# A change to a kernel

A Trainium2 kernel in raw Bass. Each change is traced through the code before it is run; then its result is given, and at the end why.

## The inputs

The reference program's inputs, by name, type and shape:

~~~text
x: float32 [64, 512, 512]
ctx_1024: float32 [64, 77, 512]
L0_xattn_Wq: float32 [512, 16, 32]
L0_xattn_Wk: float32 [512, 4, 32]
L0_xattn_Wv: float32 [512, 4, 32]
L0_xattn_Wo: float32 [32, 512]
L0_ffn_weight: float32 [512, 512]
L0_ffn_bias: float32 [512]
~~~

## The kernel

This version passes the check below. Parts that the changes do not touch are left out, as marked.

~~~python
from contextlib import ExitStack
import numpy as np
import concourse.bass as bass
from concourse import mybir
B, S, E = 64, 512, 512
CTX = 77
HEADS, GROUPS, D = 4, 4, 32
HD = HEADS * D
P = 128
EC = E // P
TPB = S // P
NP_ = B * TPB // 2
NT = B * TPB
SC = HEADS * CTX
VC = D + 2
HALF = P // 2
CHUNKS = 5
STARTS = [min(c * P, 2 * SC - P) for c in range(CHUNKS)]
FIRST_HEAD, HEADS_OF = (0, 1, 3, 4, 5), (3, 3, 2, 3, 3)
# ... lines 20 to 23 left out
UN = 2 * XS
GRP = NP_ // UN
# ... lines 26 to 31 left out
BR = 9
# ... lines 33 to 42 left out
PROJ, ROPE, SCORE, VALUE, HEAD, RESID, STAT, RSTD = range(8)
BACK = RSTD - SCORE
EPS = 1e-5
MAGIC = float(12582912 + 0x6600)
# ... lines 47 to 57 left out
def build(nc, x, ctx_in, wq, wk, wv, wo, fw, fb, ident_d, qcos_d, qsin_d, kcos_d, ksin_d, out):
    F32, F32R = mybir.dt.float32, mybir.dt.float32r
    F16, BF16 = mybir.dt.float16, mybir.dt.bfloat16
    ALU, ACT, AX = mybir.AluOpType, mybir.ActivationFunctionType, mybir.AxisListType
    SEGS = segments()
    K_DMAS, V_DMAS = HEADS, len(SEGS)
# ... lines 64 to 67 left out
    with stack:
# ... lines 69 to 75 left out
        with nc.sbuf_tensor("wkv_parts", [P, 2, EC, WC], F32R) as wkv_r, \
                nc.sbuf_tensor("cT_parts", [P, 2, 2, EC, P], F32R) as cT_parts:
            pass
        PARTS = 2 * EC * WC + 2 * 2 * EC * P
        x1_sb = sb("x1_sb", [P, SLOTS * TPB * E])
        x_sb = x1_sb[:, KEPT * TPB * E:].rearrange("p (k t e) -> p k t e", k=XS, t=TPB)
        with nc.sbuf_tensor("qm_sb", [P, 2, 2, E], F32) as qm_sb, \
                nc.sbuf_tensor("q16T_sb", [P, 2 * TPB, EC, P], F16) as q16T_sb, \
                nc.sbuf_tensor("u_sb", [P, 2, TPB, E], F32) as u_sb, \
                nc.sbuf_tensor("st_a", [P, NT], F32) as st_sb:
# ... lines 86 to 88 left out
        q_sb = sb("q_sb", [P, 2 * HD])
        qa_sb = sb("qa_sb", [P, 2 * HD])
        qb_sb = sb("qb_sb", [P, 2 * HD])
        qr_sb = sb("qr_sb", [P, 2 * HD])
        qT_sb = sb("qT_sb", [P, 2 * P])
        e_sb = sb("e_sb", [P, 2, SC])
        pT_sb = sb("pT_sb", [P, CHUNKS, P])
        pv_sb = sb("pv_sb", [P, 2, HEADS, VC])
        pw_sb = sb("pw_sb", [P, 2, HEADS, D + 1])
        pw2_sb = sb("pw2_sb", [P, 2, 2, D + 1])
        o_sb = sb("o_sb", [P, 2, D + 1])
        os_sb = sb("os_sb", [P, 2, 2, D], F32R)
        oT_sb = sb("oT_sb", [P, P], F32R)
        sq_sb = sb("sq_sb", [P, E], BF16)
        k_blk = sb("k_blk", [P, 2, 2, SC // 2])
        v_blk = sb("v_blk", [P, 2, CHUNKS, 2, max(HEADS_OF), VC])
        qcos = sb("qcos", [P, TPB, D])
        qsin = sb("qsin", [P, TPB, D])
        wqs = sb("wqs", [P, EC, HD])
        wst = sb("wst", [P, 2, E], F32R)
        bn_sb = sb("bn_sb", [P, 2, 2, 6])
        mv_sb = sb("mv_sb", [P, UN, 2, 3])
        ve_sb = sb("ve_sb", [P, 2, 2, 2])
        rs_flat = sb("rs_sb", [P, (NP_ + BACK) * 4])
        rs_sb = rs_flat[:, :].rearrange("p (j t n) -> p j t n", t=2, n=2)
        mx_sb = sb("mx_sb", [P, 2, 2, HEADS // 2])
        rinv_sb = sb("rinv_sb", [P, 2, HEADS])
        mhalf = sb("mhalf", [P, 2, 2])
        eps_sb = sb("eps_sb", [P, 2, 2])
        amax = sb("amax", [P, NT])
        mean1 = sb("mean1", [P, NT])
        cols = sb("cols", [P, 8])
# ... lines 121 to 123 left out
        ones_sb = sb("ones_sb", [P, P])
        wT = sb("wT", [P, EC, E], F16)
        bones = sb("bones", [P, P], BF16)
        brow = sb("brow", [P, E], BF16)
        rcol = sb("rcol", [BR, 8])
        a16 = sb("a16", [BR, 1], BF16)
        at = [PARTS]
# ... lines 131 to 166 left out
        xT_ps, y_ps, sc_ps, pT_ps = (
            stack.enter_context(nc.psum_tensor(n, [P, 2, 512], F32)) for n in ("xT_ps", "y_ps", "sc_ps", "pT_ps"))
        bank = [ps[:, n, :] for ps in (xT_ps, y_ps, sc_ps, pT_ps) for n in range(2)]
        def rows_of(ps, at0, n):
            return ps[:, :, at0:at0 + n * HALF].rearrange("p h (c r) -> p c h r", c=n)
        def scores():
            return sc_ps[:, :, 0:SC].rearrange("p n (h a) -> p n h a", a=CTX)
# ... lines 174 to 181 left out
        k_in = [sem(f"k_in{n}") for n in range(2)]
        v_in = [sem(f"v_in{n}") for n in range(2)]
        x1_out = [sem(f"x1_out{n}") for n in range(XS)]
# ... lines 185 to 197 left out
        rs_ready = sem("rs_ready")
        xT_done, xT_copied, q_done, q_copied = (
            sem(n) for n in ("xT_done", "xT_copied", "q_done", "q_copied"))
        rope_mul, qr_ready, qT_done, qT_copied = (
            sem(n) for n in ("rope_mul", "qr_ready", "qT_done", "qT_copied"))
        sc_done, mx_ready, sub_done, exp_done_t = (
            sem(n) for n in ("sc_done", "mx_ready", "sub_done", "exp_done_t"))
        pT_done, pT_copied, pv_done, pv_copied = (
            sem(n) for n in ("pT_done", "pT_copied", "pv_done", "pv_copied"))
        rinv_ready, o_part, o_ready, os_ready, wq_mean, wq_centred = (
            sem(n) for n in ("rinv_ready", "o_part", "o_ready", "os_ready", "wq_mean", "wq_centred"))
        wq_summed = sem("wq_summed")
        oT_done, oT_copied, y_done, added_t, sq_done, amax_done = (
            sem(n) for n in ("oT_done", "oT_copied", "y_done", "added_t", "sq_done", "amax_done"))
        bn_step, mv_ready, mean_ready = sem("bn_step"), sem("mv_ready"), sem("mean_ready")
        mid, var_ready, scale_T, scale_row, scale_B, scale_ready, bias_ready = (
            sem(n) for n in ("mid", "var_ready", "scale_T", "scale_row", "scale_B",
                             "scale_ready", "bias_ready"))
        quant_01, quant_23, qT2_done, qT2_copied, ffn_half, ffn_done, mean_added, sum_done_t = (
            sem(n) for n in ("quant_01", "quant_23", "qT2_done", "qT2_copied", "ffn_half", "ffn_done", "mean_added", "sum_done_t"))
        def at_least(eng, s, n):
            if isinstance(n, int) and n <= 0:
                return
            eng.wait_ge(s, n)
        def steps(eng, step):
            for k in range(UN):
                step(k, k, 0)
# ... lines 225 to 232 stand in the diff
            return i - lag, (k - lag) % UN, g + (k - lag) // UN
        def x1_at(kj, gj, t=None):
            off = (gj % KEPT_TURNS) * (UN * 2 * E) + kj * 2 * E
            if t is None:
                return x1_sb[:, bass.ds(off, 2 * E)]
            return x1_sb[:, bass.ds(off + t * E, E)]
        def x1_turn(g, k):
            return (g % RING) * (XS * TPB * E) + k * TPB * E
        def stat_of(a, j, t, back):
            return a[:, bass.ds((j - KEPT if back else j + B - KEPT) * TPB + t, 1)]
        def rs2_of(j, t, back):
            return rs_flat[:, bass.ds(((j - KEPT if back else j + B - KEPT) * TPB + t) * 2 + 4 * BACK + 1, 1)]
# ... lines 245 to 399 left out
        def _(pool):
# ... lines 401 to 409 left out
            def swapped(ap):
                return ap.rearrange("p (a b) -> p a b", b=2)[:, :, ::-1]
            def ctx_step(j, n, rows=P):
                pool.wait_ge(k_copied, j + 1)
                at_least(pool, kr_ready, j - 1)
                for table, dst in ((kcos, ka_sb), (ksin, kb_sb)):
                    row = table[0:rows, bass.ds(j, 1), :]
# ... lines 417 to 421 left out
                pool.tensor_tensor(kr_sb[0:rows, n, :].rearrange("p (a b) -> p a b", b=2),
                                   ka_sb[0:rows, n, :].rearrange("p (a b) -> p a b", b=2),
                                   swapped(kb_sb[0:rows, n, :]), ALU.add).then_inc(kr_ready, 1)
            pool.wait_ge(ktable_in, 32)
            for j in range(CT + 1):
                if j == KFIRST:
# ... lines 428 to 493 stand in the diff
            act.dma_start(wo4[0:D, :], wo).then_inc(wo_in, 16)
            act.wait_ge(wkv_in, 32)
            act.activation(wkv_r[:, 0, :, 0:HD], wkv[:, :, 0, :], ACT.Copy).then_inc(whi_ready, 1)
            act.activation(wv_part(0), wv_raw, ACT.Copy).then_inc(whi_ready, 1)
# ... lines 498 to 519 left out
            for j in range(CT + 3):
# ... lines 521 to 527 left out
                if (j - FW_T) % 3 == 0 and 0 <= o < EC:
                    act.wait_ge(fT_done, o + 1)
# ... lines 530 to 563 stand in the diff
                    at_least(act, q_done, j)
                    act.activation(xT_sb[:, :, :, :].rearrange("p t c (h r) -> p (t c) h r", h=2),
                                   rows_of(xT_ps, 0, 2 * EC), ACT.Copy).then_inc(xT_copied, 1)
# ... lines 567 to 602 stand in the diff
                j = g * XS + k
                at_least(act, qT2_done, 2 * j)
                act.activation(qm_sb[:, 1, 0, :], x1_sb[:, bass.ds(x1_turn(g, k) + 2 * E, E)], ACT.Copy,
                               bias=MAGIC, scale=rs2_of(j, 2, back)).then_inc(quant_23, 1)
# ... lines 607 to 612 left out
            def turn(g, k, back):
# ... lines 614 to 616 left out
                if left > 2:
                    quantise(g + (k + 2) // XS, (k + 2) % XS, back)
                if left > 1:
                    add_mean(g + (k + 1) // XS, (k + 1) % XS, (0, 1), mean_back)
                if left > 2:
# ... lines 622 to 630 stand in the diff
            with act.Fori(KEPT_TURNS, B // XS - 1) as g:
                for k in range(XS):
# ... lines 633 to 636 left out
        def _(dve):
# ... lines 638 to 674 left out
            for j in range(CT + 3):
# ... lines 676 to 722 left out
                o, part = (j - FW_TERN) // 3, (j - FW_TERN) % 3
                if 0 <= o < EC:
                    if part == 0:
                        then(dve.tensor_scalar(fpos[:, o, :], fw_sb[:, o, :], cols[:, 2:3], None, ALU.is_gt))
                    elif part == 1:
# ... lines 728 to 783 stand in the diff
                ins.then_inc(mid, 1)
                dve.wait_ge(mid, done[0])
            dve.wait_ge(amax_done, NP_)
            dve.wait_ge(rs_ready, NP_ + BACK)
# ... lines 788 to 792 left out
            dve.tensor_reduce(row_sb[0:1, 0:1], bank[0][0:1, 0:P], AX.X, ALU.max).then_inc(scale_B, 1)
            dve.wait_ge(scale_row, 2)
            mids(dve.tensor_scalar(cols[:, 4:5], bank[1][:, 0:1], 1.0 / 127.0, None, ALU.mult))
            dve.tensor_tensor(cols[:, 6:7], cols[:, 1:2], cols[:, 4:5], ALU.mult).then_inc(mid, 1)
            done[0] += 1
            mids(dve.reciprocal(cols[:, 5:6], cols[:, 4:5]))
            dve.tensor_scalar(cols[:, 6:7], cols[:, 6:7], 1e-30, None, ALU.max).then_inc(mid, 1)
# ... lines 800 to 819 stand in the diff
                dve.tensor_scalar(q16T_sb[:, 4 * par + 2 * m:4 * par + 2 * m + 2, :, :].rearrange("p t c (n r) -> p (t c) n r", n=2),
                                  ps[:, :, 0:E // 2].bitcast(F16).rearrange("p n (b r) -> p b n r", r=HALF),
                                  -HALF_OFFSET, None, ALU.add).then_inc(qT2_copied, 1)
            def add(g, k, t):
# ... lines 824 to 826 left out
                    dve.wait_ge(ffn_done, 2 * j + t // 2 + 1)
# ... lines 828 to 840 stand in the diff
                for m in range(2):
                    if left > 1:
                        unoffset(j + 1, m, (k + 1) % 2)
                    if m == 1 and left > 2:
# ... lines 845 to 852 stand in the diff
                turn(j // XS, j % XS, j + 2 >= KEPT)
# ... lines 854 to 859 left out
        def _(pe):
# ... lines 861 to 925 left out
            def held(done_by, n, count, more):
                if isinstance(n, int):
                    pe.wait_ge(done_by, n)
                else:
                    pe.wait_ge(done_by, count)
                    pe.reg_add(count, count, more)
            def halves(ps, at0, src):
                for n in range(2):
# ... lines 934 to 939 stand in the diff
                    pe.wait_ge(x_in[proj[1]], proj[2] * 16 + 16)
# ... lines 941 to 956 stand in the diff
                        held(q_copied, j, q_count, 1)
                    for t in range(2):
                        for c in range(EC):
                            last = halves(xT_ps, (t * EC + c) * HALF,
                                          x_sb[:, kj // 2, 2 * (kj % 2) + t, c * P:(c + 1) * P])
                    last.then_inc(xT_done, 1)
# ... lines 963 to 998 stand in the diff
                    for t in range(2):
                        for c in range(EC):
                            last = pe.matmul(bank[0][:, t * HD:(t + 1) * HD], xT_sb[:, t, c, :], wqs[:, c, :],
# ... lines 1002 to 1019 stand in the diff
            pe.matmul(bank[1][:, 0:1], ones_sb[0:1, :], row_sb[0:1, 0:1], start=True, stop=True)\
# ... lines 1021 to 1024 left out
            def q_T(j, m):
                at_least(pe, qT2_copied, 2 * j + m - 1)
                held(quant_23 if m else quant_01, 2 * j + 2, q23_count if m else q01_count, 2)
                for t in range(2):
                    for c in range(EC):
                        for n in range(2):
                            lo, hi, at0 = n * HALF, (n + 1) * HALF, (t * EC + c) * HALF // 2
                            q16 = qm_sb[lo:hi, m, t, c * P:(c + 1) * P].bitcast(F16)
                            last = pe.transpose(bank[2 * m + n][:, at0:at0 + HALF // 2].bitcast(F16), q16[:, ::2],
                                                ident16[lo:hi, lo:hi])
                last.then_inc(qT2_done, 1)
            def ffn(j, par, m, second):
                if second:
                    pe.wait_ge(ffn_half, 4 * j + 2 * m + 2)
# ... lines 1039 to 1059 stand in the diff
                    if more:
                        q_T(j + 1, m)
                    ffn(j, par, m, 1)
# ... lines 1063 to 1078 left out
    qcos, qsin = tables(np.arange(S).reshape(P, TPB))
# ... lines 1080 to 1101 left out
~~~

## The check

Each version is built for the chip and then run in the instruction-level simulator with its race detector on. The run must end, and the outputs must be finite and agree with the reference within bounds. A version can fail by a data race, a semaphore race, a deadlock, NaN or inf, wrong values, a read of memory that it has not written, or a refusal by the build. The simulator fills memory that was never written with NaN and refuses most reads of bytes that still belong to an earlier tile.

## Change 1, to the kernel above

~~~diff
--- before.py
+++ after.py
@@ -225,8 +225,9 @@
             with eng.Fori(1, GRP) as g:
                 for k in range(UN):
                     step(g * UN + k, k, g)
-            for k in range(RSTD):
-                step(NP_ + k, k, GRP)
+            step(NP_, 0, GRP)
+        def late(j):
+            return j, j % UN, j // UN
         def stage(i, k, g, lag):
             if isinstance(i, int) and not 0 <= i - lag < NP_:
                 return None
@@ -428,66 +429,95 @@
                     pool.wait_ge(krest_in, 32)
                 ctx_step(j, j % 2, P if j < CT else CLAST)
             pool.wait_ge(qtable_in, 32)
+            def turned(j, kj, table, dst):
+                half = slice(2 * (kj % 2), 2 * (kj % 2) + 2)
+                pool.tensor_tensor(dst[:, :].rearrange("p (t h d) -> p t h d", t=2, h=HEADS),
+                                   q_sb[:, :].rearrange("p (t h d) -> p t h d", t=2, h=HEADS),
+                                   table[:, half, :].unsqueeze(2).broadcast_to([P, 2, HEADS, D]),
+                                   ALU.mult).then_inc(rope_mul, 1)
+            def rope_first(j, kj, gj):
+                at_least(pool, qr_ready, j)
+                pool.wait_ge(q_copied, j + 1)
+                turned(j, kj, qcos, qa_sb)
+            def rope_sum(j, kj, gj):
+                at_least(pool, qT_done, j)
+                pool.wait_ge(rope_mul, 2 * j + 2)
+                pool.tensor_tensor(qr_sb[:, :].rearrange("p (a b) -> p a b", b=2),
+                                   qa_sb[:, :].rearrange("p (a b) -> p a b", b=2),
+                                   swapped(qb_sb[:, :]), ALU.add).then_inc(qr_ready, 1)
+            def var_eps(js, ks, at, score, rstd):
+                if score:
+                    pool.wait_ge(mv_ready, 2 * score[0] + 2)
+                if rstd:
+                    pool.wait_ge(sq_done, 2 * rstd[0] + 2)
+                pool.tensor_tensor(ve_sb[:, ks % 2, :, at], mv_sb[:, ks, :, 1:3][:, :, at], eps_sb[:, :, at],
+                                   ALU.add).then_inc(var_ready, 1)
+            def root(js, ks, at):
+                pool.wait_ge(var_ready, js + 1)
+                pool.tensor_tensor(rs_sb[:, bass.ds(js, 1), :, at].rearrange("p a t n -> p (a t) n"),
+                                   ve_sb[:, ks % 2, :, at], mhalf[:, :, at], ALU.pow).then_inc(rs_ready, 1)
+            def head_parts(j, kj, gj):
+                pool.wait_ge(rinv_ready, j + 1)
+                pool.tensor_tensor(pw_sb[:, :, :, :].rearrange("p t h d -> p (t h) d"),
+                                   pv_sb[:, :, :, 0:D + 1].rearrange("p t h d -> p (t h) d"),
+                                   rinv_sb[:, :, :].rearrange("p t h -> p (t h)").unsqueeze(2)
+                                   .broadcast_to([P, 2 * HEADS, D + 1]), ALU.mult).then_inc(o_part, 1)
+            def head_pairs(j, kj, gj):
+                pool.wait_ge(o_part, 2 * j + 1)
+                pool.tensor_tensor(pw2_sb[:, :, :, :], pw_sb[:, :, 0:2, :], pw_sb[:, :, 2:4, :],
+                                   ALU.add).then_inc(o_part, 1)
+            def head_sum(j, kj, gj):
+                at_least(pool, oT_done, j)
+                pool.wait_ge(o_part, 2 * j + 2)
+                pool.tensor_tensor(o_sb[:, :, :], pw2_sb[:, :, 0, :], pw2_sb[:, :, 1, :],
+                                   ALU.add).then_inc(o_ready, 1)
+                pool.tensor_tensor(os_sb[:, :, 0, :], pw2_sb[:, :, 0, 0:D], pw2_sb[:, :, 1, 0:D],
+                                   ALU.add).then_inc(o_ready, 1)
+            def head_mean(j, kj, gj):
+                pool.wait_ge(o_ready, 2 * j + 1)
+                pool.tensor_tensor(mean1[:, bass.ds(2 * j, 2)], o_sb[:, :, D], mv_sb[:, kj, :, 0],
+                                   ALU.add).then_inc(mean_ready, 1)
+            def head_low(j, kj, gj):
+                pool.wait_ge(o_ready, 2 * j + 2)
+                pool.tensor_tensor(os_sb[:, :, 1, :], o_sb[:, :, 0:D], os_sb[:, :, 0, :].bitcast(F32),
+                                   ALU.subtract).then_inc(os_ready, 1)
             def step(i, k, g):
                 proj, rope, score, value, head, resid, stat, rstd = (stage(i, k, g, lag) for lag in range(RSTD + 1))
                 js, ks = i - SCORE, (k - SCORE) % UN
                 at = slice(0 if score else 1, 2 if rstd else 1)
                 both = score or rstd
-                def turned(table, dst):
-                    half = slice(2 * (rope[1] % 2), 2 * (rope[1] % 2) + 2)
-                    pool.tensor_tensor(dst[:, :].rearrange("p (t h d) -> p t h d", t=2, h=HEADS),
-                                       q_sb[:, :].rearrange("p (t h d) -> p t h d", t=2, h=HEADS),
-                                       table[:, half, :].unsqueeze(2).broadcast_to([P, 2, HEADS, D]),
-                                       ALU.mult).then_inc(rope_mul, 1)
                 if rope:
-                    j, kj, gj = rope
-                    at_least(pool, qr_ready, j)
-                    pool.wait_ge(q_copied, j + 1)
-                    turned(qcos, qa_sb)
+                    rope_first(*rope)
                 if both:
-                    if score:
-                        pool.wait_ge(mv_ready, 2 * score[0] + 2)
-                    if rstd:
-                        pool.wait_ge(sq_done, 2 * rstd[0] + 2)
-                    pool.tensor_tensor(ve_sb[:, k % 2, :, at], mv_sb[:, ks, :, 1:3][:, :, at], eps_sb[:, :, at],
-                                       ALU.add).then_inc(var_ready, 1)
+                    var_eps(js, ks, at, score, rstd)
                 if rope:
-                    turned(qsin, qb_sb)
+                    turned(*rope[:2], qsin, qb_sb)
                 if both:
-                    pool.wait_ge(var_ready, js + 1)
-                    pool.tensor_tensor(rs_sb[:, bass.ds(js, 1), :, at].rearrange("p a t n -> p (a t) n"),
-                                       ve_sb[:, k % 2, :, at], mhalf[:, :, at], ALU.pow).then_inc(rs_ready, 1)
+                    root(js, ks, at)
                 if head:
-                    j, kj, gj = head
-                    pool.wait_ge(rinv_ready, j + 1)
-                    pool.tensor_tensor(pw_sb[:, :, :, :].rearrange("p t h d -> p (t h) d"),
-                                       pv_sb[:, :, :, 0:D + 1].rearrange("p t h d -> p (t h) d"),
-                                       rinv_sb[:, :, :].rearrange("p t h -> p (t h)").unsqueeze(2)
-                                       .broadcast_to([P, 2 * HEADS, D + 1]), ALU.mult).then_inc(o_part, 1)
+                    head_parts(*head)
                 if rope:
-                    j, kj, gj = rope
-                    at_least(pool, qT_done, j)
-                    pool.wait_ge(rope_mul, 2 * j + 2)
-                    pool.tensor_tensor(qr_sb[:, :].rearrange("p (a b) -> p a b", b=2),
-                                       qa_sb[:, :].rearrange("p (a b) -> p a b", b=2),
-                                       swapped(qb_sb[:, :]), ALU.add).then_inc(qr_ready, 1)
+                    rope_sum(*rope)
                 if head:
-                    j, kj, gj = head
-                    pool.wait_ge(o_part, 2 * j + 1)
-                    pool.tensor_tensor(pw2_sb[:, :, :, :], pw_sb[:, :, 0:2, :], pw_sb[:, :, 2:4, :],
-                                       ALU.add).then_inc(o_part, 1)
-                    at_least(pool, oT_done, j)
-                    pool.wait_ge(o_part, 2 * j + 2)
-                    pool.tensor_tensor(o_sb[:, :, :], pw2_sb[:, :, 0, :], pw2_sb[:, :, 1, :],
-                                       ALU.add).then_inc(o_ready, 1)
-                    pool.tensor_tensor(os_sb[:, :, 0, :], pw2_sb[:, :, 0, 0:D], pw2_sb[:, :, 1, 0:D],
-                                       ALU.add).then_inc(o_ready, 1)
-                    pool.wait_ge(o_ready, 2 * j + 1)
-                    pool.tensor_tensor(mean1[:, bass.ds(2 * j, 2)], o_sb[:, :, D], mv_sb[:, kj, :, 0],
-                                       ALU.add).then_inc(mean_ready, 1)
-                    pool.wait_ge(o_ready, 2 * j + 2)
-                    pool.tensor_tensor(os_sb[:, :, 1, :], o_sb[:, :, 0:D], os_sb[:, :, 0, :].bitcast(F32),
-                                       ALU.subtract).then_inc(os_ready, 1)
+                    head_pairs(*head)
+                    head_sum(*head)
+                    head_mean(*head)
+                    head_low(*head)
+            steps(pool, step)
+            last = NP_ - 1
+            at = slice(0, 2)
+            var_eps(last, last % UN, at, late(last), late(last - BACK))
+            root(last, last % UN, at)
+            for j in range(last - 2, last + 1):
+                head_parts(*late(j))
+                head_pairs(*late(j))
+                head_sum(*late(j))
+                head_low(*late(j))
+                head_mean(*late(j))
+            at = slice(1, 2)
+            for js in range(NP_, NP_ + BACK):
+                var_eps(js, js % UN, at, None, late(js - BACK))
+                root(js, js % UN, at)
             steps(pool, step)
         @block.scalar
         def _(act):
@@ -530,34 +560,47 @@
                     act.activation(wT[:, :, o * P:(o + 1) * P],
                                    bank[6 + o % 2][:, 0:E // 2].bitcast(F16).rearrange("p (c r) -> p c r", c=EC),
                                    ACT.Copy).then_inc(fT_copied, 1)
+            def values_copy(j, kj, gj):
+                act.wait_ge(pv_done, j + 1)
+                at_least(act, o_part, 2 * j)
+                act.activation(pv_sb[:, :, :, :].rearrange("p t h d -> p (t h d)"),
+                               bank[6][:, 0:2 * HEADS * VC], ACT.Copy).then_inc(pv_copied, 1)
+            def queries_copy(j, kj, gj, resid):
+                act.wait_ge(qT_done, j + 1)
+                if resid:
+                    act.wait_ge(oT_done, resid[0] + 1)
+                at_least(act, sc_done, j)
+                act.activation(qT_sb[:, :].rearrange("p (c h r) -> p c h r", c=2, h=2), rows_of(sc_ps, SC, 2),
+                               ACT.Copy).then_inc(qT_copied, 1)
+            def heads_copy(j, kj, gj, src):
+                act.wait_ge(oT_done, j + 1)
+                at_least(act, y_done, j)
+                act.activation(oT_sb[:, :].rearrange("p (c h r) -> p c h r", c=1, h=2), src,
+                               ACT.Copy).then_inc(oT_copied, 1)
+            def square(j, kj, gj, t):
+                act.wait_ge(added_t, 2 * j + t + 1)
+                at_least(act, sq_done, 2 * j + t)
+                act.activation(sq_sb[:, :], x1_at(kj, gj, t), ACT.Square, scale=E ** -0.5,
+                               accum_out=mv_sb[:, (kj + BACK) % UN, t, 2:3]).then_inc(sq_done, 1)
+            def weights_copy(j, kj, gj):
+                act.wait_ge(pT_done, j + 1)
+                at_least(act, pv_done, j)
+                act.activation(pT_sb[:, :, :].rearrange("p c (h r) -> p c h r", h=2),
+                               rows_of(pT_ps, 0, CHUNKS), ACT.Copy).then_inc(pT_copied, 1)
+            def exponential(j, kj, gj):
+                act.wait_ge(rs_ready, j + 1)
+                act.wait_ge(sub_done, j + 1)
+                for t in range(2):
+                    act.activation(e_sb[:, t, :], e_sb[:, t, :], ACT.Exp,
+                                   scale=rs_sb[:, bass.ds(j, 1), t, 0]).then_inc(exp_done_t, 1)
             def step(i, k, g):
                 proj, rope, score, value, head, resid, stat, rstd = (stage(i, k, g, lag) for lag in range(RSTD + 1))
-                def square(t):
-                    j, kj, gj = stat
-                    act.wait_ge(added_t, 2 * j + t + 1)
-                    at_least(act, sq_done, 2 * j + t)
-                    act.activation(sq_sb[:, :], x1_at(kj, gj, t), ACT.Square, scale=E ** -0.5,
-                                   accum_out=mv_sb[:, (kj + BACK) % UN, t, 2:3]).then_inc(sq_done, 1)
                 if head:
-                    j, kj, gj = head
-                    act.wait_ge(pv_done, j + 1)
-                    at_least(act, o_part, 2 * j)
-                    act.activation(pv_sb[:, :, :, :].rearrange("p t h d -> p (t h d)"),
-                                   bank[6][:, 0:2 * HEADS * VC], ACT.Copy).then_inc(pv_copied, 1)
+                    values_copy(*head)
                 if score:
-                    j, kj, gj = score
-                    act.wait_ge(qT_done, j + 1)
-                    if resid:
-                        act.wait_ge(oT_done, resid[0] + 1)
-                    at_least(act, sc_done, j)
-                    act.activation(qT_sb[:, :].rearrange("p (c h r) -> p c h r", c=2, h=2), rows_of(sc_ps, SC, 2),
-                                   ACT.Copy).then_inc(qT_copied, 1)
+                    queries_copy(*score, resid)
                 if resid:
-                    j, kj, gj = resid
-                    act.wait_ge(oT_done, j + 1)
-                    at_least(act, y_done, j)
-                    act.activation(oT_sb[:, :].rearrange("p (c h r) -> p c h r", c=1, h=2), rows_of(sc_ps, SC + P, 1),
-                                   ACT.Copy).then_inc(oT_copied, 1)
+                    heads_copy(*resid, rows_of(sc_ps, SC + P, 1))
                 if proj:
                     j, kj, gj = proj
                     act.wait_ge(xT_done, j + 1)
@@ -567,36 +610,49 @@
                     if isinstance(j, int) and j == 0:
                         keys_out(CT, CLAST)
                 if stat:
-                    square(0)
+                    square(*stat, 0)
                 if value:
-                    j, kj, gj = value
-                    act.wait_ge(pT_done, j + 1)
-                    at_least(act, pv_done, j)
-                    act.activation(pT_sb[:, :, :].rearrange("p c (h r) -> p c h r", h=2),
-                                   rows_of(pT_ps, 0, CHUNKS), ACT.Copy).then_inc(pT_copied, 1)
+                    weights_copy(*value)
                 if stat:
-                    square(1)
+                    square(*stat, 1)
                 if score:
-                    j, kj, gj = score
-                    act.wait_ge(rs_ready, j + 1)
-                    act.wait_ge(sub_done, j + 1)
-                    for t in range(2):
-                        act.activation(e_sb[:, t, :], e_sb[:, t, :], ACT.Exp,
-                                       scale=rs_sb[:, bass.ds(j, 1), t, 0]).then_inc(exp_done_t, 1)
+                    exponential(*score)
                 if proj:
                     j, kj, gj = proj
                     act.wait_ge(q_done, j + 1)
                     at_least(act, rope_mul, 2 * j)
                     act.activation(q_sb[:, :], bank[0][:, 0:2 * HD], ACT.Copy).then_inc(q_copied, 1)
             steps(act, step)
+            last = NP_ - 1
+            turned = rows_of(xT_ps, 0, 1)
+            values_copy(*late(last - 2))
+            queries_copy(*late(last), None)
+            weights_copy(*late(last - 1))
+            heads_copy(*late(last - 3), turned)
+            square(*late(last - 4), 0)
+            values_copy(*late(last - 1))
+            exponential(*late(last))
+            weights_copy(*late(last))
+            heads_copy(*late(last - 2), turned)
+            square(*late(last - 4), 1)
+            square(*late(last - 3), 0)
+            values_copy(*late(last))
+            square(*late(last - 3), 1)
+            heads_copy(*late(last - 1), turned)
+            square(*late(last - 2), 0)
+            heads_copy(*late(last), turned)
+            square(*late(last - 2), 1)
+            for j in (last - 1, last):
+                square(*late(j), 0)
+                square(*late(j), 1)
             act.wait_ge(scale_ready, 1)
             act.wait_ge(mean_ready, NP_)
-            def quantise(g, k, back):
+            def quantise(g, k, back, ts=(0, 1)):
                 j = g * XS + k
                 if back:
                     act.wait_ge(x1_in[k], (g - KEPT_TURNS) * 16 + 16)
                 at_least(act, qT2_done, 2 * j - 1)
-                for t in range(2):
+                for t in ts:
                     act.activation(qm_sb[:, 0, t, :], x1_sb[:, bass.ds(x1_turn(g, k) + t * E, E)], ACT.Copy,
                                    bias=MAGIC, scale=rs2_of(j, t, back)).then_inc(quant_01, 1)
             def quantise_2(g, k, back):
@@ -622,9 +678,10 @@
                     quantise_2(g + (k + 2) // XS, (k + 2) % XS, back)
                 if left > 1:
                     add_mean(g + (k + 1) // XS, (k + 1) % XS, (2, 3), mean_back)
-            for k in range(2):
-                quantise(0, k, False)
-                quantise_2(0, k, False)
+            quantise(0, 0, False, (0,))
+            quantise_2(0, 0, False)
+            quantise(0, 1, False)
+            quantise_2(0, 1, False)
             add_mean(0, 0, range(TPB), False)
             for j in range(KEPT):
                 turn(j // XS, j % XS, j + 2 >= KEPT)
@@ -728,56 +785,73 @@
                         then(dve.tensor_scalar(fneg[:, o, :], fw_sb[:, o, :], cols[:, 3:4], None, ALU.is_lt))
                     else:
                         dve.tensor_tensor(w16[:, o, :], fpos[:, o, :], fneg[:, o, :], ALU.subtract).then_inc(f_tern, 1)
+            def inverse(j, kj, gj):
+                dve.wait_ge(pv_copied, j + 1)
+                dve.reciprocal(rinv_sb[:, :, :], pv_sb[:, :, :, D + 1]).then_inc(rinv_ready, 1)
+            def largest_score(j, kj, gj):
+                at_least(dve, pT_done, j)
+                dve.wait_ge(sc_done, j + 1)
+                dve.tensor_reduce(mx_sb[:, :, :, :].rearrange("p n t h -> p n (t h)"), scores(),
+                                  AX.X, ALU.max).then_inc(mx_ready, 1)
+            def below_largest(j, kj, gj):
+                dve.wait_ge(mx_ready, j + 1)
+                dve.tensor_tensor(e_sb[:, :, :].rearrange("p t (n h a) -> p n t h a", n=2, a=CTX),
+                                  scores().rearrange("p n (t h) a -> p n t h a", t=2),
+                                  mx_sb[:, :, :, :].unsqueeze(4).broadcast_to([P, 2, 2, HEADS // 2, CTX]),
+                                  ALU.subtract).then_inc(sub_done, 1)
+            def add_rows(j, kj, gj):
+                if kj % 2 == 0:
+                    dve.wait_ge(x1_out[kj // 2], gj * 16 + 16)
+                for t in range(2):
+                    dve.wait_ge(y_done, j + 1)
+                    dve.scalar_tensor_tensor(out=x1_at(kj, gj, t), in0=x_sb[:, kj // 2, 2 * (kj % 2) + t, :],
+                                             scalar=mv_sb[:, kj, t, 0:1], in1=y_ps[:, t, :],
+                                             op0=ALU.subtract, op1=ALU.add).then_inc(added_t, 1)
+            def largest_row(j, kj, gj):
+                dve.wait_ge(added_t, 2 * j + 2)
+                dve.tensor_reduce(amax[:, bass.ds(2 * j, 2)],
+                                  x1_at(kj, gj).rearrange("p (t e) -> p t e", t=2), AX.X, ALU.max,
+                                  apply_absolute_value=True).then_inc(amax_done, 1)
             def step(i, k, g):
                 proj, rope, score, value, head, resid, stat, rstd = (stage(i, k, g, lag) for lag in range(RSTD + 1))
                 if head:
-                    j, kj, gj = head
-                    dve.wait_ge(pv_copied, j + 1)
-                    dve.reciprocal(rinv_sb[:, :, :], pv_sb[:, :, :, D + 1]).then_inc(rinv_ready, 1)
+                    inverse(*head)
                 if rope:
                     j, kj, gj = rope
                     dve.bn_stats(bn_sb[:, kj % 2, 1, :], x_sb[:, kj // 2, 2 * (kj % 2) + 1, :]).then_inc(bn_step, 1)
+                    dve.wait_ge(bn_step, 2 * j + 2)
                 if score:
-                    j, kj, gj = score
-                    at_least(dve, pT_done, j)
-                    if rope:
-                        dve.wait_ge(bn_step, 2 * rope[0] + 2)
-                    dve.wait_ge(sc_done, j + 1)
-                    dve.tensor_reduce(mx_sb[:, :, :, :].rearrange("p n t h -> p n (t h)"), scores(),
-                                      AX.X, ALU.max).then_inc(mx_ready, 1)
+                    largest_score(*score)
                 if rope:
                     j, kj, gj = rope
-                    if not score:
-                        dve.wait_ge(bn_step, 2 * j + 2)
                     for t in range(2):
                         dve.bn_aggr(mv_sb[:, kj, t, 0:2], bn_sb[:, kj % 2, t, :]).then_inc(mv_ready, 1)
                 if score:
-                    j, kj, gj = score
-                    dve.wait_ge(mx_ready, j + 1)
-                    dve.tensor_tensor(e_sb[:, :, :].rearrange("p t (n h a) -> p n t h a", n=2, a=CTX),
-                                      scores().rearrange("p n (t h) a -> p n t h a", t=2),
-                                      mx_sb[:, :, :, :].unsqueeze(4).broadcast_to([P, 2, 2, HEADS // 2, CTX]),
-                                      ALU.subtract).then_inc(sub_done, 1)
+                    below_largest(*score)
                 if proj:
                     j, kj, gj = proj
                     dve.wait_ge(x_in[kj], gj * 16 + 16)
                     dve.bn_stats(bn_sb[:, kj % 2, 0, :], x_sb[:, kj // 2, 2 * (kj % 2), :]).then_inc(bn_step, 1)
                 if resid:
-                    j, kj, gj = resid
-                    if kj % 2 == 0:
-                        dve.wait_ge(x1_out[kj // 2], gj * 16 + 16)
-                    for t in range(2):
-                        dve.wait_ge(y_done, j + 1)
-                        dve.scalar_tensor_tensor(out=x1_at(kj, gj, t), in0=x_sb[:, kj // 2, 2 * (kj % 2) + t, :],
-                                                 scalar=mv_sb[:, kj, t, 0:1], in1=y_ps[:, t, :],
-                                                 op0=ALU.subtract, op1=ALU.add).then_inc(added_t, 1)
+                    add_rows(*resid)
                 if stat:
-                    j, kj, gj = stat
-                    dve.wait_ge(added_t, 2 * j + 2)
-                    dve.tensor_reduce(amax[:, bass.ds(2 * j, 2)],
-                                      x1_at(kj, gj).rearrange("p (t e) -> p t e", t=2), AX.X, ALU.max,
-                                      apply_absolute_value=True).then_inc(amax_done, 1)
+                    largest_row(*stat)
             steps(dve, step)
+            last = NP_ - 1
+            inverse(*late(last - 2))
+            largest_score(*late(last))
+            below_largest(*late(last))
+            inverse(*late(last - 1))
+            largest_row(*late(last - 4))
+            add_rows(*late(last - 3))
+            largest_row(*late(last - 3))
+            inverse(*late(last))
+            add_rows(*late(last - 2))
+            largest_row(*late(last - 2))
+            add_rows(*late(last - 1))
+            add_rows(*late(last))
+            largest_row(*late(last - 1))
+            largest_row(*late(last))
             done[0] = 0
             def mids(ins):
                 done[0] += 1
@@ -800,20 +874,21 @@
             done[0] += 1
             dve.tensor_scalar(rs2_all, rs2_all, cols[:, 5:6], None, ALU.mult).then_inc(scale_ready, 1)
             dve.wait_ge(mid, done[0])
-            a, a1, a2, part, row = (cols[0:BR, 3:4], rcol[:, 6:7], rcol[:, 7:8], a16[:, :], rcol[:, 3:4])
-            mids(dve.reciprocal(a, cols[0:BR, 6:7]))
-            mids(dve.tensor_copy(part, a))
-            mids(dve.tensor_tensor(a1, a, part, ALU.subtract))
-            mids(dve.tensor_scalar(row, part, rcol[:, 0:1], None, ALU.mult))
-            mids(dve.tensor_copy(part, a1))
-            mids(dve.tensor_tensor(a2, a1, part, ALU.subtract))
-            mids(dve.scalar_tensor_tensor(out=row, in0=part, scalar=rcol[:, 1:2], in1=row,
-                                          op0=ALU.mult, op1=ALU.add))
-            mids(dve.scalar_tensor_tensor(out=row, in0=a2, scalar=rcol[:, 2:3], in1=row,
-                                          op0=ALU.mult, op1=ALU.add))
-            mids(dve.tensor_scalar(bones[0:BR, :], ones_sb[0:BR, :], row, None, ALU.mult))
-            dve.tensor_copy(brow[HALF:HALF + BR, :], brow[0:BR, :])
-            dve.tensor_copy(bones[HALF:HALF + BR, :], bones[0:BR, :]).then_inc(bias_ready, 1)
+            def bias_rows():
+                a, a1, a2, part, row = (cols[0:BR, 3:4], rcol[:, 6:7], rcol[:, 7:8], a16[:, :], rcol[:, 3:4])
+                mids(dve.reciprocal(a, cols[0:BR, 6:7]))
+                mids(dve.tensor_copy(part, a))
+                mids(dve.tensor_tensor(a1, a, part, ALU.subtract))
+                mids(dve.tensor_scalar(row, part, rcol[:, 0:1], None, ALU.mult))
+                mids(dve.tensor_copy(part, a1))
+                mids(dve.tensor_tensor(a2, a1, part, ALU.subtract))
+                mids(dve.scalar_tensor_tensor(out=row, in0=part, scalar=rcol[:, 1:2], in1=row,
+                                              op0=ALU.mult, op1=ALU.add))
+                mids(dve.scalar_tensor_tensor(out=row, in0=a2, scalar=rcol[:, 2:3], in1=row,
+                                              op0=ALU.mult, op1=ALU.add))
+                mids(dve.tensor_scalar(bones[0:BR, :], ones_sb[0:BR, :], row, None, ALU.mult))
+                dve.tensor_copy(brow[HALF:HALF + BR, :], brow[0:BR, :])
+                dve.tensor_copy(bones[HALF:HALF + BR, :], bones[0:BR, :]).then_inc(bias_ready, 1)
             def unoffset(j, m, par):
                 dve.wait_ge(qT2_done, 2 * j + m + 1)
                 ps = (xT_ps, y_ps)[m]
@@ -828,13 +903,14 @@
                 dve.scalar_tensor_tensor(out=x1_sb[:, bass.ds(x1_turn(g, k) + t * E, E)], in0=bank[4 + t][:, :],
                                          scalar=cols[:, 6:7], in1=u_sb[:, k % 2, t, :], op0=ALU.mult,
                                          op1=ALU.add).then_inc(sum_done_t, 1)
-            def quantise(g, k, back):
+            def quantise(g, k, back, t=3):
                 j = g * XS + k
                 if back:
                     dve.wait_ge(x1_in[k], (g - KEPT_TURNS) * 16 + 16)
                 at_least(dve, qT2_done, 2 * j)
-                dve.tensor_scalar(qm_sb[:, 1, 1, :], x1_sb[:, bass.ds(x1_turn(g, k) + 3 * E, E)],
-                                  rs2_of(j, 3, back), MAGIC, ALU.mult, ALU.add).then_inc(quant_23, 1)
+                dve.tensor_scalar(qm_sb[:, t // 2, 1, :], x1_sb[:, bass.ds(x1_turn(g, k) + t * E, E)],
+                                  rs2_of(j, t, back), MAGIC, ALU.mult, ALU.add)\
+                   .then_inc(quant_23 if t == 3 else quant_01, 1)
             def turn(g, k, back):
                 j = g * XS + k
                 left = B - j if isinstance(j, int) else B
@@ -845,8 +921,10 @@
                         quantise(g + (k + 2) // XS, (k + 2) % XS, back)
                     for t in range(2):
                         add(g, k, 2 * m + t)
+            quantise(0, 0, False, 1)
             quantise(0, 0, False)
             unoffset(0, 0, 0)
+            bias_rows()
             unoffset(0, 1, 0)
             quantise(0, 1, False)
             for j in range(KEPT):
@@ -934,6 +1012,53 @@
                     lo, hi = n * HALF, (n + 1) * HALF
                     last = pe.transpose(ps[0:src.shape[1], n, at0:at0 + HALF], src[lo:hi, :], ident[lo:hi, lo:hi])
                 return last
+            def turn_queries(j, kj, gj):
+                held(qr_ready, j + 1, qr_count, 1)
+                for t in range(2):
+                    last = halves(sc_ps, SC + t * HALF, qr_sb[:, t * HD:(t + 1) * HD])
+                last.then_inc(qT_done, 1)
+            def turn_heads(j, kj, gj, ps, at0):
+                held(os_ready, j + 1, o_count, 1)
+                halves(ps, at0, os_sb[:, :, :, :].rearrange("p t a d -> p (t a d)").bitcast(F32)).then_inc(oT_done, 1)
+            def turn_weights(j, kj, gj):
+                at_least(pe, pv_copied, j)
+                held(exp_done_t, 2 * j + 2, exp_count, 2)
+                both = e_sb[:, :, :].rearrange("p t s -> p (t s)")
+                for c, start in enumerate(STARTS):
+                    last = halves(pT_ps, c * HALF, both[:, start:start + P])
+                last.then_inc(pT_done, 1)
+            def score_products(j, kj, gj, resid):
+                slot, par = kj // 4, kj // 2 % 2
+                if kj % 4 == 0:
+                    pe.wait_ge(k_in[slot], (gj + 1) * (K_DMAS * 16))
+                if resid:
+                    pe.wait_ge(oT_copied, resid[0] + 1)
+                pe.wait_ge(qT_copied, j + 1)
+                for t in range(2):
+                    for n in range(2):
+                        lo, hi, w = n * HALF, (n + 1) * HALF, SC // 2
+                        last = pe.matmul(sc_ps[:, n, t * w:(t + 1) * w], qT_sb[lo:hi, t * P:(t + 1) * P],
+                                         k_blk[lo:hi, slot, par, :], start=True, stop=True)
+                last.then_inc(sc_done, 1)
+            def output_products(j, kj, gj):
+                at_least(pe, added_t, 2 * j)
+                pe.wait_ge(oT_copied, j + 1)
+                for w in range(2):
+                    for t in range(2):
+                        rows = slice(t * HALF, (t + 1) * HALF)
+                        last = pe.matmul(y_ps[:, t, :], oT_sb[rows, :], wst[rows, w, :], start=w == 0, stop=w == 1)
+                last.then_inc(y_done, 1)
+            def value_products(j, kj, gj):
+                slot, par = kj // 4, kj // 2 % 2
+                if kj % 4 == 0:
+                    pe.wait_ge(v_in[slot], (gj + 1) * (V_DMAS * 16))
+                pe.wait_ge(pT_copied, j + 1)
+                for c in (0, 2, 4, 1, 3):
+                    at0, n = FIRST_HEAD[c] * VC, HEADS_OF[c]
+                    last = pe.matmul(bank[6][:, at0:at0 + n * VC], pT_sb[:, c, :],
+                                     v_blk[:, slot, c, par, 0:n, :].rearrange("p h d -> p (h d)"),
+                                     start=c == 0, stop=c == 3)
+                last.then_inc(pv_done, 1)
             def step(i, k, g):
                 proj, rope, score, value, head, resid, stat, rstd = (stage(i, k, g, lag) for lag in range(RSTD + 1))
                 if proj:
@@ -941,16 +1066,9 @@
                 if score or resid:
                     at_least(pe, sub_done, min(i - SCORE, NP_) if isinstance(i, int) else i - SCORE)
                 if score:
-                    j, kj, gj = score
-                    held(qr_ready, j + 1, qr_count, 1)
-                    for t in range(2):
-                        last = halves(sc_ps, SC + t * HALF, qr_sb[:, t * HD:(t + 1) * HD])
-                    last.then_inc(qT_done, 1)
+                    turn_queries(*score)
                 if resid:
-                    j, kj, gj = resid
-                    held(os_ready, j + 1, o_count, 1)
-                    halves(sc_ps, SC + P, os_sb[:, :, :, :].rearrange("p t a d -> p (t a d)").bitcast(F32))\
-                        .then_inc(oT_done, 1)
+                    turn_heads(*resid, sc_ps, SC + P)
                 if proj:
                     j, kj, gj = proj
                     if not isinstance(j, int) or j > 0:
@@ -963,36 +1081,11 @@
                     if isinstance(j, int) and j == 0:
                         ctx_kT(CT, CT % 4, CLAST)
                 if value:
-                    j, kj, gj = value
-                    at_least(pe, pv_copied, j)
-                    held(exp_done_t, 2 * j + 2, exp_count, 2)
-                    both = e_sb[:, :, :].rearrange("p t s -> p (t s)")
-                    for c, start in enumerate(STARTS):
-                        last = halves(pT_ps, c * HALF, both[:, start:start + P])
-                    last.then_inc(pT_done, 1)
+                    turn_weights(*value)
                 if score:
-                    j, kj, gj = score
-                    slot, par = kj // 4, kj // 2 % 2
-                    if kj % 4 == 0:
-                        pe.wait_ge(k_in[slot], (gj + 1) * (K_DMAS * 16))
-                    if resid:
-                        pe.wait_ge(oT_copied, resid[0] + 1)
-                    pe.wait_ge(qT_copied, j + 1)
-                    for t in range(2):
-                        for n in range(2):
-                            lo, hi, w = n * HALF, (n + 1) * HALF, SC // 2
-                            last = pe.matmul(sc_ps[:, n, t * w:(t + 1) * w], qT_sb[lo:hi, t * P:(t + 1) * P],
-                                             k_blk[lo:hi, slot, par, :], start=True, stop=True)
-                    last.then_inc(sc_done, 1)
+                    score_products(*score, resid)
                 if resid:
-                    j, kj, gj = resid
-                    at_least(pe, added_t, 2 * j)
-                    pe.wait_ge(oT_copied, j + 1)
-                    for w in range(2):
-                        for t in range(2):
-                            rows = slice(t * HALF, (t + 1) * HALF)
-                            last = pe.matmul(y_ps[:, t, :], oT_sb[rows, :], wst[rows, w, :], start=w == 0, stop=w == 1)
-                    last.then_inc(y_done, 1)
+                    output_products(*resid)
                 if proj:
                     j, kj, gj = proj
                     pe.wait_ge(xT_copied, j + 1)
@@ -1002,18 +1095,24 @@
                                              start=c == 0, stop=c == EC - 1)
                     last.then_inc(q_done, 1)
                 if value:
-                    j, kj, gj = value
-                    slot, par = kj // 4, kj // 2 % 2
-                    if kj % 4 == 0:
-                        pe.wait_ge(v_in[slot], (gj + 1) * (V_DMAS * 16))
-                    pe.wait_ge(pT_copied, j + 1)
-                    for c in (0, 2, 4, 1, 3):
-                        at0, n = FIRST_HEAD[c] * VC, HEADS_OF[c]
-                        last = pe.matmul(bank[6][:, at0:at0 + n * VC], pT_sb[:, c, :],
-                                         v_blk[:, slot, c, par, 0:n, :].rearrange("p h d -> p (h d)"),
-                                         start=c == 0, stop=c == 3)
-                    last.then_inc(pv_done, 1)
+                    value_products(*value)
             steps(pe, step)
+            last = NP_ - 1
+            pe.wait_ge(sub_done, last)
+            turn_queries(*late(last))
+            turn_weights(*late(last - 1))
+            score_products(*late(last), None)
+            pe.wait_ge(q_copied, NP_)
+            turn_heads(*late(last - 3), xT_ps, 0)
+            value_products(*late(last - 1))
+            output_products(*late(last - 3))
+            turn_weights(*late(last))
+            turn_heads(*late(last - 2), xT_ps, 0)
+            value_products(*late(last))
+            output_products(*late(last - 2))
+            for j in (last - 1, last):
+                turn_heads(*late(j), xT_ps, 0)
+                output_products(*late(j))
             pe.wait_ge(scale_T, 1)
             pe.matmul(bank[0][0:1, 0:P], cols[:, 2:3], ident[:, :], start=True, stop=True).then_inc(scale_row, 1)
             pe.wait_ge(scale_B, 1)
@@ -1039,21 +1138,22 @@
                 else:
                     at_least(pe, sum_done_t, 4 * j + 2 * m - 2)
                     pe.wait_ge(qT2_copied, 2 * j + m + 1)
-                    for n in range(2):
-                        rows = slice(n * HALF, (n + 1) * HALF)
-                        pe.matmul(bank[4 + 2 * m + n][:, :], bones[rows, :], brow[rows, :], start=True, stop=False)
                 for c in range(EC):
                     for n in range(2):
                         rows, t = slice(n * HALF, (n + 1) * HALF), 2 * m + (n ^ second)
-                        last = pe.matmul(bank[4 + t][:, :], q16T_sb[rows, 4 * par + t, c, :], wT[rows, c, :], start=False,
-                                         stop=second == 1 and c == EC - 1)
+                        last = pe.matmul(bank[4 + t][:, :], q16T_sb[rows, 4 * par + t, c, :], wT[rows, c, :],
+                                         start=second == 0 and c == 0, stop=False)
                         if c == EC - 1 and not second:
                             last.then_inc(ffn_half, 1)
                 if second:
+                    if isinstance(j, int) and j == 0:
+                        pe.wait_ge(bias_ready, 1)
+                    for n in range(2):
+                        rows, t = slice(n * HALF, (n + 1) * HALF), 2 * m + (n ^ second)
+                        last = pe.matmul(bank[4 + t][:, :], bones[rows, :], brow[rows, :], start=False, stop=True)
                     last.then_inc(ffn_done, 1)
             q_T(0, 0)
             q_T(0, 1)
-            pe.wait_ge(bias_ready, 1)
             def batch(j, par, more=True):
                 for m in range(2):
                     ffn(j, par, m, 0)
~~~

### Trace

1. The hunks in order.
- `steps`: the static epilogue of seven steps becomes `step(NP_, 0, GRP)`, and `late(j)` is new.
- Pool: the step body becomes helpers (`turned`, `rope_first`, `var_eps`, `root`, `head_*`). A call `steps(pool, step)` and a hand-written tail are added. Buffers written: qa_sb, qb_sb, qr_sb, ve_sb, rs_sb, pw_sb, pw2_sb, o_sb, os_sb, mean1. Semaphores raised: rope_mul, qr_ready, var_ready, rs_ready, o_part, o_ready, mean_ready, os_ready.
- Act: helpers and a tail; the tail's `heads_copy` reads xT_ps. `quantise` gets `ts`, and batch 0's t=1 moves to DVE.
- DVE: helpers, a tail, `bias_rows` deferred, `quantise` gets `t`.
- PE: helpers, a tail with `turn_heads` into xT_ps, and bias products moved to the end of each FFN group (banks 4 to 7).

2. Sizes. NP_ = 64*4/2 = 128 and BACK = 5. UN = 2*XS; XS is in a left-out line, and the two `k_in` slots with `kj // 4` fit UN = 8. Step i = 128 runs rope 127, score 126, value 125, head 124, resid 123, stat 122 and rstd 121. Still owed are score 127, value 126-127, head 125-127, resid 124-127, stat 123-127 and rstd 122-127. The PE tail has turn_queries and score_products 127, turn_weights 126 and 127, and heads 124 to 127. Act has squares 123 to 127. DVE has inverse 125 to 127, add_rows 124 to 127 and largest_row 123 to 127. Nothing is missing.

3. Can the tails deadlock?
- PE `turn_weights(126)` waits pv_copied 126. Act opens with `values_copy(125)`, which needs pv_done 126 and o_part 250, both from step 128.
- `score_products(127)` needs qT_copied 128, Act's second item.
- `turn_heads(124)` needs os_ready 125, from head 124.
- Act `values_copy(126)` needs o_part 252: Pool's head 125 needs rinv_ready 126 (DVE's first item) and, in `head_sum`, oT_done 125.
- `exponential(127)` needs sub_done 128; DVE does it second, after pT_done 127 and sc_done 128.
- `turn_weights(127)` needs pv_copied 127, ahead of the exponential on Act.
- `values_copy(127)` stands behind `square(124, 0)`, which needs added_t 249; DVE's `add_rows(124)` precedes `inverse(127)`.
- `heads_copy(127)` needs oT_done 128, and PE reaches it with added_t 252 already reachable.
No cycle appears.

4. xT_ps reuse: is `turn_heads(125)` ordered after Act's read of 124? `output_products(124)` waits `oT_copied` 125 first, and `q_copied` NP_ closes the older use of bank 0. Closed.

5. Pool tail, count of rs_ready. `root` runs for js = 0 to 126 in the steps, then 127, then 128 to 132, which is 133 = NP_ + BACK. DVE's `dve.wait_ge(rs_ready, NP_ + BACK)` is met exactly when the tail ends. Parity: `ks % 2` equals the old `k % 2`, since SCORE is 2 and UN is even.

6. What follows the Pool tail? The added text has `+            steps(pool, step)` before `last = NP_ - 1`. After the loop over `range(NP_, NP_ + BACK)` there is an unmarked context line `steps(pool, step)`, directly before `@block.scalar`. Could this be a misreading of the hunk? Its header says 66 old and 95 new lines. It holds 18 context lines, 48 removed and 77 added, so 66 and 95. Both calls stand. Act, DVE and PE each have one call followed by the tail. Pool therefore runs all 129 steps a second time.

7. Does the second run block? Its largest needs are those of step 128: q_copied 128, qT_done 127, rinv_ready 125, oT_done 124, sq_done 244, mv_ready 254. All have been reached by the end of the first run and its tail. No wait holds Pool back, so it does not hang; it runs freely beside phase two.

8. First trips of the second run. Step 1, rope 0: `rope_first` writes qa_sb, `turned(*rope[:2], qsin, qb_sb)` writes qb_sb, and rope_mul goes from 256 to 258. `rope_sum` then does `pool.wait_ge(rope_mul, 2 * j + 2)`, a wait for 2 that was met long ago, and reads qa_sb and qb_sb. That wait no longer names the writes just made. Likewise `root` waits var_ready 1 while the count is above 133, and reads the ve_sb just written. The Trainium skill's page on the GPSIMD engine says that consecutive Pool instructions are no barrier between its cores and that completion gates only what waits on the semaphore. Each core here keeps its own partitions, so on the chip these pairs may be harmless; whether the detector counts them does not need settling, because of the next step.

9. Cross-engine accesses. In the second run at i = 7, rstd 0 gives js = 5 and `at = slice(0, 2)`, so `root` writes `rs_sb[:, 5, :, 0:2]`, and so on up to js = 126. Column n = 1 is the per-token scale. DVE, once rs_ready is 133, runs `dve.tensor_scalar(rs2_all, rs2_all, cols[:, 5:6], None, ALU.mult)`; the definition of rs2_all is left out, but `rs2_of` addresses column 1 of rs_flat at offset 4*BACK + 1, and Act reads it as `scale=rs2_of(j, t, back)` and DVE in `quantise`. DVE's only order against Pool is rs_ready 133, reached before the second run begins, and Pool's second run waits for nothing from phase two: neither scale_ready nor quant_01 is among its waits. So the Pool writes and the Act and DVE reads of the same rs_flat bytes are unordered. Follow-up question: could an early Pool finish order them? No semaphore from the second run is awaited beyond the first run's final counts, so no schedule supplies an edge.

10. The same holds for `head_mean`, which rewrites `mean1[:, bass.ds(2 * j, 2)]` while Act, released by `act.wait_ge(mean_ready, NP_)`, goes on to `add_mean`, whose body is left out. The rewritten values would also be wrong: pv_sb and rinv_sb hold pair 127, and unscaled rstd values replace the scaled ones.

11. Remaining places. `quantise(0, 0, False, (0,))` on Act and DVE's `t=1` each add one to quant_01, and `q_T(0, 0)` waits for 2, so both are needed and both arrive. For the FFN, `start=second == 0 and c == 0` starts each bank's group, and the bias closes it after `bias_ready`. That is consistent with the first_mm rule of the Trainium skill's PSUM page, since each bank is then closed by its bias matmul. `bias_rows` sits between unoffset(0, 0) and unoffset(0, 1). PE reaches `bias_ready` only after ffn(0, 0, 0, 0), which needs just qT2_copied 1, so no cycle forms.

12. Weighing. The tails on all four engines close, and the FFN change closes. The repeated `steps(pool, step)` does not: Pool rewrites rs_flat and mean1 while DVE and Act use them, with no semaphore between, on every schedule. Wrong values would follow too, but the race detector meets the unordered accesses first. No wait's threshold depends on the extra increments, so a semaphore race is less likely. The forecast is a data race.

Verdict before the run: it fails with a data race (chance of passing: 4 in 100).

### Result

The version failed with a data race.

~~~text
RaceCondition: Single-core race (core 0)
READ(qa_sb) without proper synchronization with prior op WRITE(qa_sb) which is Pool instruction #1549, but this READ is only synchronized with Pool instructions through #1547.
Prior Instruction I-1983 :  PL TensorTensor wait:S[q_copied]>=1 out=[dt.float32@qa_sb_set:[[256, 128], [1, 256]]] in=[dt.float32@q_sb_set:[[256, 128], [1, 256]], dt.float32@qcos_set:[[128, 128], [32, 2], [0, 4], [1, 32]]] op=AluOpType.mult  update:S[rope_mul]++1
Current Instruction I-1986 :  PL TensorTensor wait:S[rope_mul]>=2 out=[dt.float32@qr_sb_set:[[256, 128], [1, 256]]] in=[dt.float32@qa_sb_set:[[256, 128], [1, 256]], dt.float32@qb_sb_set+1:[[256, 128], [2, 128], [-1, 2]]] op=AluOpType.add  update:S[qr_ready]++1
~~~

## Trying a fix

Steps 6 and 8 found it: Pool #1549 writes `qa_sb`, and the stale `rope_mul` wait for 2 does not cover it; the read is synchronized only with Pool instructions through #1547. Drop the call after the tail. DVE's first `quantise` likewise lacks proof that its `rs2_all` write landed; it needs `scale_ready`.

~~~diff
--- before.py
+++ after.py
@@ -519,5 +519,4 @@
                 var_eps(js, js % UN, at, None, late(js - BACK))
                 root(js, js % UN, at)
-            steps(pool, step)
         @block.scalar
         def _(act):
@@ -922,4 +921,5 @@
                     for t in range(2):
                         add(g, k, 2 * m + t)
+            dve.wait_ge(scale_ready, 1)
             quantise(0, 0, False, 1)
             quantise(0, 0, False)
~~~

With one Pool run, each `rope_mul` and `var_ready` count again names the writes just made, and `rs_ready` still ends at 133. The `scale_ready` increment comes from the earlier `rs2_all` write on DVE, so its wait cannot block and orders the scales that the deferred `bias_rows` used to cover. The remaining risk is a fault hidden behind the first one, such as the `bias_ready` wait if left-out code starts batch 0 with a register. A pass is likely. Chance of passing: 85 in 100.

The patched version passed the check.

The run confirms both edits together; it was not run on a chip, and the `scale_ready` hunk was not tested alone. The `rope_mul` wait for 2 by itself reaches only as far as the two products of pair 0 in the first run; #1547 is as far as all the waits before the read reach together. Deleting the second Pool call cures the fault and gives up nothing of the change, since the first call and the tail already finish every pair. The added wait orders DVE's read after its own write of the scales, which rests on the likely extent of the left-out `rs2_all`. No other printed place needs mending.

## Why change 1 failed

A wait covers a write only if its count needs the increment of that write or of an instruction ordered after it; the rule comes from the message and the code. Before the change Pool ran its steps once, so each of its `rope_mul`, `o_part` and `o_ready` thresholds needed the increments of its own pair. The surviving call starts again at pair 0, where the first run has already met the thresholds.

For DVE's `quantise`, the `mids` waits at the start of the bias chain stood between the write of the scales and their read; deferring the chain to `bias_rows` took them away. That pair was never reported by a run.

A chip would be harmed, though not clearly by the reported pair, since each Q7 core rereads its own partitions. The second pass rewrites the rs_flat scales of pairs 0 to 121 from stale mv_sb while DVE and Act use them.

The trace in hindsight. Step 6 decided it, by noticing the doubled call; step 8 named the kind of pair that the message reports but left open whether the detector counts it. The result settles that: it does. Step 3 has one false detail, "DVE does it second": `below_largest`, which raises `sub_done`, is the third call of the DVE tail. Step 11 checked only quant_01's count for the moved `quantise` and passed over its read of rs_flat, whose writer signals `scale_ready`; the patched version adds that wait. Its reason for the `first_mm` rule is also wrong: the rule is met because the first matmul of each bank's group has `start` set, not because the bias matmul closes the group. The rs_flat and mean1 overwrites of steps 9 and 10 were not reported by the run, and are absent from the patched version. Step 9 leaned on the left-out definition of rs2_all, step 10 on the left-out body of `add_mean`.

To carry over. When a loop body is refactored and a hand-written tail added, read the diff's context lines for a surviving copy of the old call: with monotonic semaphores, a second pass over the same thresholds finds every wait already met. For an instruction moved earlier, check that some wait or an explicit drain still covers the write it reads, a wait through the increment of that write, of an instruction ordered after it or, where a compute instruction made it, of a later compute instruction on the same engine.
